# A change to a kernel

A Trainium2 kernel in raw Bass. Each change is traced through the code before it is run; then its result is given, and at the end why.

## The inputs

From the reference program:

~~~python
kernel_name = 'mk_vit_tower_cls_d1_tok_img256_r4_722f26'
~~~

The reference program's inputs, by name, type and shape:

~~~text
x: float32 [4, 64, 128, 64]
cls_tok: float32 [1, 1, 64]
L0_tok_W: float32 [64, 1152]
L0_attn_Wq: float32 [64, 64]
L0_attn_bq: float32 [64]
L0_attn_Wk: float32 [64, 64]
L0_attn_bk: float32 [64]
L0_attn_Wv: float32 [64, 64]
L0_attn_bv: float32 [64]
L0_attn_beta: float32 [2]
L0_ffn_Wg: float32 [64, 8]
L0_ffn_bg: float32 [8]
L0_ffn_W1: float32 [8, 64, 256]
L0_ffn_b1: float32 [8, 256]
L0_ffn_W2: float32 [8, 256, 64]
L0_ffn_b2: float32 [8, 64]
~~~

## The kernel

This version passes the check below. Parts that the changes do not touch are left out, as marked.

~~~python
from contextlib import ExitStack
import numpy as np
import concourse.bass as bass
from concourse import mybir
F32 = mybir.dt.float32
F16 = mybir.dt.float16
ALU = mybir.AluOpType
ACT = mybir.ActivationFunctionType
AX_X = mybir.AxisListType.X
B, C, T, V = 4, 64, 128, 64
PATCH, STRIDE = 16, 8
NP = T // STRIDE
NBLK = NP + 1
NF = 2 * (PATCH // 2 + 1)
D = 64
SEQ = V * NP
TILES = SEQ // 128
ALL = B * TILES + 1
CLS = B * SEQ
COLS = CLS + B
E, H = 8, 256
# ... lines 22 to 25 left out
GATE_STEPS = 14
CROWS = 3 * TILES
PERIODS = (24.0, 720.0)
XB = NBLK * 4 * V
# ... lines 30 to 32 left out
def build(nc, x, cls_tok, wf, wqk, wv, beta, wg, bg, w1, b1, w2, b2,
          dft, ident, qtab, ktab, negmask, before, sel, out):
    ctx = ExitStack()
    with ctx:
        def sb(name, shape, dt=F32):
            return ctx.enter_context(nc.sbuf_tensor(name, shape, dt))
        def sem(name):
            return ctx.enter_context(nc.semaphore(name))
        xs = sb("xs", [128, B * XB])
        def later(first, n):
            assert first + n <= B * XB
            return xs[:, first:first + n]
        AD, AE = ALL * D, ALL * E * E
# ... lines 46 to 52 stand in the diff
        wcur = later(own + AD + 2 * AE, AD // 2).bitcast(F16).rearrange("p (t g e) -> p t g e", g=2, e=32)
        esum = later(own + 2 * AD + 2 * AE, SEQ)
        eterm = later(own + 2 * AD + 2 * AE + SEQ, SEQ)
        esplit = eterm.bitcast(F16).rearrange("p (g n) -> p g n", g=2)
        ic = sb("ic", [128, 2 * 128])
        ident32 = ic[:, 0:128]
        ident16 = sb("ident16", [128, 128], F16)
# ... lines 60 to 63 left out
        FH = parts[:, :].bitcast(F16)
        fold = sb("fold", [128, D])
        fold16 = sb("fold16", [128, D], F16)
        wp_sb = sb("wp_sb", [128, 3 * D])
        WPh = sb("WPh", [128, 3 * D], F16)
        WPl = sb("WPl", [128, 3 * D], F16)
        bp_sb = sb("bp_sb", [128, 3 * D])
        bias16 = sb("bias16", [128, 3 * D], F16)
        ones16 = sb("ones16", [128, 512], F16)
        h_tok = sb("h_tok", [128, B * TILES + 1, D])
# ... lines 74 to 76 left out
        nt16 = sb("nt16", [128, TILES + 1, 2 * D], F16)
# ... lines 78 to 80 left out
        xT = sb("xT", [128, SEQ], F16)
        QA = sb("QA", [128, COLS], F16)
# ... lines 83 to 88 stand in the diff
        qcol = sb("qcol", [128, 2])
        Vh = sb("Vh", [128, B * TILES, D + 1], F16)
        Vl = sb("Vl", [128, B * TILES, D + 1], F16)
        Vc = sb("Vc", [CROWS, D + 1])
        vch = sb("vch", [CROWS, D + 1], F16)
        vcl = sb("vcl", [CROWS, D + 1], F16)
        own_hi = sb("own_hi", [CROWS, TILES], F16)
        vsel_lo = sb("vsel_lo", [CROWS, TILES, D + 1], F16)
        vsel = sb("vsel", [CROWS, TILES, D + 1], F16)
        ckey = sb("ckey", [128, 2, TILES])
        ckey16 = sb("ckey16", [128, CROWS], F16)
        ckeyT = sb("ckeyT", [CROWS, 128], F16)
        Pz32 = sb("Pz32", [128, B * TILES])
        Pzh = sb("Pzh", [128, B * 33], F16)
        Pzl = sb("Pzl", [128, B * 33], F16)
        Pzc = sb("Pzc", [1, B])
        mpart = sb("mpart", [128, TILES, 3])
        mneg = sb("mneg", [128, TILES], F16)
        mcls = sb("mcls", [128, 4])
        rden = sb("rden", [128, TILES])
        FA = sb("FA", [128, CLS + 128], F16)
        w1f = sb("w1f", [128, COLS // 2])
        WA = sb("WA", [128, E * H], F16)
# ... lines 112 to 122 stand in the diff
        bg_sb = sb("bg_sb", [128, E])
        before_sb = sb("before_sb", [128, E * E])
# ... lines 125 to 134 left out
        scls = sb("scls", [B, D])
        rcls = sb("rcls", [B, 1])
        ps = ctx.enter_context(nc.psum_tensor("ps", [128, 8, 512], F32))
        def banks(first, count=1):
            return ps[:, first:first + count, :].rearrange("p b n -> p (b n)")
        x_landed = [sem(f"x_landed{b}") for b in range(B)]
        x0_first = sem("x0_first")
        padded = sem("padded")
        emb_w_landed = sem("emb_w_landed")
        ident_landed = sem("ident_landed")
# ... lines 145 to 148 left out
        ffn_w_landed = sem("ffn_w_landed")
        gate_w_landed = sem("gate_w_landed")
        stored = sem("stored")
# ... lines 152 to 160 left out
        w1_lo = sem("w1_lo")
# ... lines 162 to 233 left out
        cq_acc = sem("cq_acc")
        cq_recip = sem("cq_recip")
# ... lines 236 to 242 stand in the diff
        b2_lo = sem("b2_lo")
        n2_T = sem("n2_T")
        f_hi = sem("f_hi")
# ... lines 246 to 249 left out
        gate_step = sem("gate_step")
# ... lines 251 to 253 left out
        wT_copied = sem("wT_copied")
        hid_done = sem("hid_done")
# ... lines 256 to 263 stand in the diff
        sum_lo = sem("sum_lo")
        fold_done = sem("fold_done")
        tokens_done = sem("tokens_done")
# ... lines 267 to 270 left out
        ocls_step = sem("ocls_step")
        PART_RING, P_RING, SCORE_RING, HID_RING = 4, 2, 2, 8
        ORDER = (("class", 0, 1, "key", 2, 3, 4, 5, 6, 7, "row"), (0, 1, 2, 3, 4, 5, 6, 7, "row"))
        def side(b, what, bank):
            if what == "key":
                b += 1
            if b == 0:
                return 1
            return 2 + (b - 1) * len(ORDER[bank]) + (ORDER[bank].index(what) if b < B else 0)
        PAIRS = E // 2
        def tile_count(c):
            return TILES if c < B else 1
        def tiles_of(c):
            return slice(c * TILES, c * TILES + tile_count(c))
        def tokens_of(c):
            return slice(c * SEQ, c * SEQ + 128 * tile_count(c))
        def wT_count(c):
            return SEQ if c < B else B
        def wT_cols(c):
            return slice(c * SEQ, c * SEQ + wT_count(c))
# ... lines 291 to 298 left out
        LOW_ON_VECTOR = {(0, 7), (1, 7), (2, 7), (3, 3), (3, 4), (3, 5), (3, 6), (3, 7)}
        def low_of(b, t):
# ... lines 301 to 306 stand in the diff
        def outputs_of(x):
            return x // 2 - HID_RING // 2
# ... lines 309 to 320 left out
        def load_half(engine, b, h):
            to = xs[64 * h:64 * h + 64, b * XB:(b + 1) * XB].rearrange("p (j n) -> p j n", n=4 * V)
            src = x[b].rearrange("c (j h q) v -> h c j (q v)", h=2, q=4)[h]
            if b == 0:
                engine.dma_start(to[:, 0:FIRST, :], src[:, 0:FIRST, :]).then_inc(x0_first, 16)
                engine.dma_start(to[:, FIRST:NP, :], src[:, FIRST:NP, :]).then_inc(x_landed[b], 16)
            else:
                engine.dma_start(to[:, 0:NP, :], src).then_inc(x_landed[b], 16)
        def blocks_of(b):
            return xs[:, b * XB:(b + 1) * XB].rearrange("p (j q v) -> p j q v", q=4, v=V)
        def last_step(b):
            return blocks_of(b)[64:128, NP - 1, 3:4, :].broadcast_to([64, 4, V])
        def norm_banks(k):
            return banks(6 if k == B else 4, 2)
# ... lines 335 to 350 left out
        def _(sp):
            sp.dma_start(wf_sb[:, :, :], wf.rearrange("p (r n) -> p r n", n=128)).then_inc(emb_w_landed, 16)
            load_half(sp, 0, 0)
            for g in range(2):
                sp.dma_start(wp_sb[64 * g:64 * g + 64, 0:2 * D], wqk[0:D, :]).then_inc(proj_w_landed, 16)
                sp.dma_start(wp_sb[64 * g:64 * g + 64, 2 * D:3 * D], wv[0:D, :]).then_inc(proj_w_landed, 16)
            sp.wait_ge(bias_cleared, 1)
            for g in range(2):
                sp.dma_start(bp_sb[32 * g:32 * g + 1, 0:2 * D], wqk[D:D + 1, :]).then_inc(proj_w_landed, 16)
                sp.dma_start(bp_sb[32 * g:32 * g + 1, 2 * D:3 * D], wv[D:D + 1, :]).then_inc(proj_w_landed, 16)
            for b in range(1, B):
                load_half(sp, b, 0)
            for b in range(B):
                sp.dma_start(KA[64:128, b * SEQ:(b + 1) * SEQ], ktab[:, 0:SEQ]).then_inc(ktab_landed, 16)
            sp.dma_start(KA[64:128, CLS:COLS], ktab[:, SEQ:SEQ + B]).then_inc(ktab_landed, 16)
            w1_d = w1.rearrange("e d h -> d e h")
            for g in range(2):
                sp.dma_start(w1f[64 * g:64 * g + 64, 0:E * H].rearrange("p (e h) -> p e h", e=E), w1_d).then_inc(ffn_w_landed, 16)
            sp.dma_start(w2_sb[:, :, :], w2.rearrange("e (j p) d -> p (e j) d", p=128)).then_inc(ffn_w_landed, 16)
            sp.dma_start(b1_sb[:, :], b1).then_inc(ffn_w_landed, 16)
# ... lines 371 to 377 stand in the diff
            sp.dma_start(before_sb[:, :], before.broadcast_to([128, E * E])).then_inc(gate_w_landed, 16)
            for b in range(1, B):
                part = slice(b * SEQ, (b + 1) * SEQ)
                sp.wait_ge(q_hi, b + 2)
# ... lines 382 to 391 stand in the diff
                             h_tok[:, (B - 1) * TILES + 4 * k:(B - 1) * TILES + 4 * k + 4, :]).then_inc(stored, 16)
            sp.wait_ge(stored, 16 * (B + 2))
        @block.scalar
        def _(act):
# ... lines 396 to 399 left out
            act.dma_start(h_tok[0:CROWS, B * TILES, :], cls_tok[0].broadcast_to([CROWS, D])).then_inc(cls_landed, 16)
# ... lines 401 to 405 left out
            for o, m, summed in G_PARTS:
                nc.scalar.activation(G[64:128, :, :, o:o + m], summed(1), ACT.Copy).then_inc(emb_w_ready, 1)
# ... lines 408 to 410 left out
            def copy_parts(b):
                act.wait_ge(emb_done, b + 1)
                by_token = parts_of(b).rearrange("p (v n) -> p n v", n=NP)
                nc.scalar.activation(by_token, ps[:, b % 2, :].rearrange("p (n v) -> p n v", n=NP), ACT.Copy).then_inc(parts_copied, 1)
# ... lines 415 to 420 left out
            def take_tokens(b):
                act.wait_ge(tok_done, b + 1)
                nc.scalar.activation(h_tok[:, b * TILES:(b + 1) * TILES, :].rearrange("p (h j) d -> p j h d", h=2), summed_tokens(b, 0), ACT.Copy).then_inc(tok_copied, 1)
            def split_high(b):
                act.wait_ge(n1_scaled, b + 1)
                nc.scalar.activation(nt16[:, 0:TILES, 0:D], n32[:, 0:TILES, :], ACT.Copy).then_inc(n1_hi, 1)
            def take_transposed(k, n):
                act.wait_ge(norm_T, k + 1)
                nc.scalar.activation(xT[:, 0:n], norm_banks(k)[:, 0:n], ACT.Copy).then_inc(xT_copied, 1)
            def project_queries_hi(k, cols, n):
                act.wait_ge(qk_done, k + 1)
                nc.scalar.activation(QB[0:64, cols], banks(6, 2)[0:64, 0:n], ACT.Copy, scale=QSCALE / WSCALE).then_inc(q_hi, 1)
            def project_keys_hi(k, cols, n):
                act.wait_ge(qk_done, k + 1)
                nc.scalar.activation(KB[64:128, cols], banks(6, 2)[64:128, 0:n], ACT.Copy, scale=1 / WSCALE).then_inc(k_hi, 1)
            def project_hi(k, cols, n):
                project_queries_hi(k, cols, n)
                project_keys_hi(k, cols, n)
            def project_hi_again(k, cols):
                act.wait_ge(q_hi, k + 1)
                nc.scalar.activation(QA[0:64, cols], QB[0:64, cols], ACT.Copy).then_inc(hi_again, 1)
                act.wait_ge(k_hi, k + 1)
                nc.scalar.activation(KA[0:64, cols], KB[64:128, cols], ACT.Copy).then_inc(hi_again, 1)
            def values_hi(b):
                act.wait_ge(v_done, b + 2)
                nc.scalar.activation(Vh[:, b * TILES:(b + 1) * TILES, 0:D], ps[:, value_bank(b), :].rearrange("p (t d) -> p t d", d=D),
                                     ACT.Copy, scale=1 / WSCALE).then_inc(v_hi, 1)
# ... lines 448 to 452 left out
            nc.scalar.activation(WPh[:, :], wp_sb[:, :], ACT.Copy, scale=WSCALE).then_inc(proj_w_hi, 1)
            nc.scalar.activation(bias16[:, :], bp_sb[:, :], ACT.Copy, scale=WSCALE).then_inc(proj_w_hi, 1)
            take_transposed(0, CROWS)
            project_hi(0, slice(CLS, COLS), B)
            project_hi_again(0, slice(CLS, COLS))
            act.wait_ge(v_done, 1)
            nc.scalar.activation(Vc[:, 0:D], ps[0:CROWS, 4, 0:D], ACT.Copy, scale=1 / WSCALE).then_inc(v_hi, 1)
            copy_parts(0)
            load_half(act, 3, 1)
            square_first(0)
# ... lines 463 to 469 stand in the diff
                act.wait_ge(b2_landed, 32)
                nc.scalar.activation(B2A[:, :], b2f[:, :], ACT.Copy).then_inc(b2_hi, 1)
# ... lines 472 to 483 left out
            def row_of_maxima(b):
                for k in range(2):
                    act.wait_ge(side_full[k], side(b, "row", k))
                    row, bank = row_of(b, k)
                    nc.scalar.activation(QA[64:65, b * SEQ + 512 * k:b * SEQ + 512 * k + 512], ps[row:row + 1, bank, :],
                                         ACT.Copy).then_inc(side_free[k], 1)
# ... lines 490 to 492 left out
            def exponentials(b):
                for t in range(TILES):
                    act.wait_ge(score_done, b * TILES + t + 1)
                    act.wait_ge(hi_used, b * TILES + t + 1)
                    nc.scalar.activation(Phi[:, t % PART_RING, :], banks(2 * (t % 2), 2), ACT.Exp).then_inc(phi_done, 1)
# ... lines 498 to 509 left out
                    if b * TILES + t >= P_RING:
                        act.wait_ge(*low_of(*divmod(b * TILES + t - P_RING, TILES)))
                    nc.scalar.activation(P32[:, t % P_RING, :], banks(2 * (t % 2), 2), ACT.Exp).then_inc(exp_done, 1)
# ... lines 513 to 530 left out
                nc.scalar.activation(Pzc[:, :], ps[0:1, 6, B * TILES:B * TILES + B], ACT.Exp).then_inc(cq_exp, 1)
            def take_norm(c):
# ... lines 533 to 549 stand in the diff
            class_key(0)
            for b in range(B):
                exponentials(b)
            def gelu(b, x):
                n = tile_at(x % HT)
                act.wait_ge(hid_done, b * HT + x + 1)
                if not (b == 0 and x < HID_RING):
                    before = outputs_of(x)
                    act.wait_ge(pair_done if before % 2 else first_done, b * PAIRS + before // 2 + 1)
                nc.scalar.activation(hid(x), banks(2 * (x % 2), 2), ACT.Gelu,
                                     bias=b1_sb[:, n:n + 1], scale=1.0 / WSCALE).then_inc(gelu_done, 1)
            def beside(b, u):
                if b == 0:
                    if u == 1:
# ... lines 564 to 571 stand in the diff
                if u == 0 and b == 1:
                    take_weights(1)
# ... lines 574 to 580 left out
                    take_norm(B)
                elif u == 4 and b == B - 1:
# ... lines 583 to 590 stand in the diff
            for b in range(B):
                for u in range(HT // 2):
# ... lines 593 to 596 left out
            act.wait_ge(ocls_step, 4)
            act.dma_start(out[:, 0, :], h_tok[0:B, B * TILES, :]).then_inc(stored, 16)
        @block.vector
        def _(dve):
            nc.vector.memset(h_tok[:, B * TILES, :], 0.0).then_inc(clstok_cleared, 1)
# ... lines 602 to 607 left out
            nc.vector.tensor_copy(ident16[:, :], ic[:, 0:128]).then_inc(ident16_set, 1)
# ... lines 609 to 624 left out
            def norm_centre(k, src, rows, tiles):
# ... lines 626 to 628 left out
                nc.vector.scalar_tensor_tensor(centred[r, s, :], spread(stats[r, 0, s], [rows, tiles, D]), -1.0 / D, src,
                                               ALU.mult, ALU.add).then_inc(ln_centred, 1)
# ... lines 631 to 634 left out
            def norm_scale(k, rows, tiles, to):
                r, s = slice(0, rows), slice(0, tiles)
                dve.wait_ge(ln_rstd, k + 1)
                nc.vector.tensor_tensor(to, centred[r, s, :], spread(stats[r, 4, s], [rows, tiles, D]), ALU.mult).then_inc(ln_done, 1)
# ... lines 639 to 648 left out
            nc.vector.scalar_tensor_tensor(WPl[:, :], wp_sb[:, :], WSCALE, WPh[:, :], ALU.mult, ALU.subtract).then_inc(proj_w_lo, 1)
            nc.vector.scalar_tensor_tensor(bias16[32:64, :], bp_sb[32:64, :], WSCALE, bias16[32:64, :], ALU.mult, ALU.subtract).then_inc(proj_w_lo, 1)
            dve.wait_ge(aug_landed, 48)
            nc.vector.tensor_scalar(qtab_sb[96:128, :], qtab_sb[96:128, :], qcol[96:128, 0:1], None, ALU.mult).then_inc(qaug_scaled, 1)
# ... lines 653 to 655 left out
            nc.vector.scalar_tensor_tensor(QA[96:128, 0:SEQ], qhi[96:128, 0:SEQ], qcol[96:128, 1:2],
                                           qtab_sb[96:128, 0:SEQ], ALU.mult, ALU.add).then_inc(qaug_ready, 1)
            nc.vector.scalar_tensor_tensor(QA[96:128, CLS:COLS], qhi[96:128, SEQ:SEQ + B], qcol[96:128, 1:2],
                                           qtab_sb[96:128, SEQ:SEQ + B], ALU.mult, ALU.add).then_inc(qaug_ready, 1)
# ... lines 660 to 662 left out
            def first_hi_again():
# ... lines 664 to 666 left out
                nc.vector.tensor_copy(KA[0:64, 0:SEQ], KB[64:128, 0:SEQ]).then_inc(hi_first, 1)
            def project_queries_low(k, cols, n):
                dve.wait_ge(q_hi, k + 1)
                nc.vector.scalar_tensor_tensor(QB[64:128, cols], banks(6, 2)[0:64, 0:n], QSCALE / WSCALE, QB[0:64, cols],
                                               ALU.mult, ALU.subtract).then_inc(q_lo, 1)
            def project_keys_low(k, cols, n):
                dve.wait_ge(k_hi, k + 1)
                nc.vector.scalar_tensor_tensor(KB[0:64, cols], banks(6, 2)[64:128, 0:n], 1 / WSCALE, KB[64:128, cols],
                                               ALU.mult, ALU.subtract).then_inc(k_lo, 1)
# ... lines 676 to 678 left out
            def third_values_hi():
                dve.wait_ge(v_done, B)
                nc.vector.tensor_scalar(Vh[:, (B - 2) * TILES:(B - 1) * TILES, 0:D], ps[:, value_bank(B - 2), :].rearrange("p (t d) -> p t d", d=D),
                                        1 / WSCALE, None, ALU.mult).then_inc(v_hi_third, 1)
            def values_low(b):
# ... lines 684 to 688 left out
                nc.vector.scalar_tensor_tensor(Vl[:, tiles, 0:D], ps[:, value_bank(b), :].rearrange("p (t d) -> p t d", d=D), 1 / WSCALE,
                                               Vh[:, tiles, 0:D], ALU.mult, ALU.subtract).then_inc(v_lo, 1)
# ... lines 691 to 693 left out
            def scale_first(b):
# ... lines 695 to 697 left out
                nc.vector.tensor_tensor(by_half(n32[:, 0:TILES, :]), summed_tokens(b, 1), rstd, ALU.mult).then_inc(n1_scaled, 1)
# ... lines 699 to 701 left out
            def scale_last():
                dve.wait_ge(n1_rstd, B)
                nc.vector.tensor_tensor(n32[:, 0:TILES, :], centred[:, 0:TILES, :], spread(stats[:, 4, 0:TILES], [128, TILES, D]),
                                        ALU.mult).then_inc(n1_scaled, 1)
# ... lines 706 to 766 left out
            def split_class_key(b):
                dve.wait_ge(ckey_exp, b + 1)
                nc.vector.tensor_copy(ckey16[:, 0:2 * TILES].rearrange("p (r t) -> p r t", r=2),
                                      ckey[:, 1, :].unsqueeze(1).broadcast_to([128, 2, TILES])).then_inc(ckey_hi, 1)
                dve.wait_ge(ckey_hi, b + 1)
                nc.vector.tensor_tensor(ckey16[:, 2 * TILES:CROWS], ckey[:, 1, :], ckey16[:, 0:TILES], ALU.subtract).then_inc(ckey_lo, 1)
# ... lines 773 to 779 left out
            def normalise(b):
# ... lines 781 to 784 left out
                for i in range(TILES):
                    tokens = h_tok[:, b * TILES + i, :]
                    last = nc.vector.scalar_tensor_tensor(tokens, sums[:, i // 4, i % 4, 0:D], rden[:, i:i + 1], tokens, ALU.mult, ALU.add)
# ... lines 788 to 799 left out
            def norm_again(c):
                dve.wait_ge(f_hi, c + 1)
                nc.vector.tensor_copy(FH[64:128, 512 * c:512 * c + 512], FA[0:64, c * SEQ + 512:(c + 1) * SEQ]).then_inc(f_again, 1)
            def step(q, i, ins):
                ins.then_inc(gate_step, 1)
                dve.wait_ge(gate_step, GATE_STEPS * q + i)
# ... lines 806 to 823 left out
            def gate_weights(q):
# ... lines 825 to 834 left out
                nc.vector.tensor_copy(wcur[:, s, 0, 0:E], weights[:, s, :]).then_inc(w_ready, 1)
                dve.wait_ge(w_ready, 2 * q + 1)
                nc.vector.tensor_tensor(wcur[:, s, 1, 0:E], weights[:, s, :], wcur[:, s, 0, 0:E], ALU.subtract).then_inc(w_ready, 1)
# ... lines 838 to 842 left out
            def low_parts(b, first, last):
                for t in range(first, last):
                    if (b, t) in LOW_ON_VECTOR:
                        low_part(b, t)
# ... lines 847 to 851 left out
            split_class_key(0)
# ... lines 853 to 857 left out
            for b in range(B - 1):
# ... lines 859 to 871 left out
                if b == 0:
                    split_low(3)
# ... lines 874 to 881 stand in the diff
            class_row_maxima()
            class_key_rows(B - 1)
            norm_variance(N2, 128, TILES)
            low_parts(B - 1, 3, 5)
            second_scale(0)
            low_parts(B - 1, 5, 7)
            norm_again(0)
            low_parts(B - 1, 7, TILES)
# ... lines 890 to 894 left out
            mine = h_tok[0:B, B * TILES, :]
# ... lines 896 to 898 left out
            nc.vector.scalar_tensor_tensor(mine, ps[0:B, 7, 0:D], rcls[:, :], mine, ALU.mult, ALU.add).then_inc(cq_added, 1)
            gate_weights(0)
            norm_variance(N2 + 1, 128, TILES)
            def split_sum(b):
                dve.wait_ge(sum_ready, (b + 1) * (PAIRS - 1))
                nc.vector.tensor_copy(esplit[:, 0, :], esum).then_inc(sum_hi, 1)
                dve.wait_ge(sum_hi, b + 1)
                nc.vector.tensor_tensor(esplit[:, 1, :], esum, esplit[:, 0, :], ALU.subtract).then_inc(sum_lo, 1)
            def add_tokens(b):
                tokens = h_tok[:, b * TILES:(b + 1) * TILES, :]
                dve.wait_ge(fold_done, b + 1)
                nc.vector.tensor_tensor(tokens, ps[:, 6, :].rearrange("p (t d) -> p t d", d=D), tokens, ALU.add).then_inc(tokens_done, 1)
            def class_bias():
                dve.wait_ge(hcls_done, 1)
                nc.vector.scalar_tensor_tensor(hcls[:, :, :], ps[:, 7, 0:HT * B].rearrange("p (n c) -> p n c", c=B), 1.0 / WSCALE,
                                               b1_sb[:, :].unsqueeze(2).broadcast_to([128, HT, B]), ALU.mult, ALU.add).then_inc(hcls_biased, 1)
            def class_token():
                dve.wait_ge(ocls_done, 1)
                nc.vector.tensor_tensor(ocls[:, :, :], ps[0:B, 7, :].rearrange("p (e d) -> p e d", d=D),
                                        weights[0:B, B * TILES, :].unsqueeze(2).broadcast_to([B, E, D]), ALU.mult).then_inc(ocls_step, 1)
                nc.vector.tensor_tensor(mine, ps[0:B, 6, 0:D], mine, ALU.add).then_inc(ocls_step, 1)
                dve.wait_ge(ocls_step, 2)
                nc.vector.tensor_reduce(scls[:, :], ocls[:, :, :].rearrange("p e d -> p d e"), AX_X, ALU.add).then_inc(ocls_step, 1)
# ... lines 922 to 928 stand in the diff
                elif p == 1 and b:
                    dve.wait_ge(fold_done, b)
                elif p > 1:
# ... lines 932 to 938 stand in the diff
                        second_scale(1)
                        second_centre(2)
# ... lines 941 to 970 left out
            for b in range(B):
                for u in range(HT // 2):
                    if u == 0 and b:
                        term(b - 1, PAIRS - 1)
# ... lines 975 to 981 left out
                        split_sum(b - 1)
                    beside(b, u)
# ... lines 984 to 995 stand in the diff
                tokens = h_tok[:, (B - 1) * TILES + 4 * k:(B - 1) * TILES + 4 * k + 4, :]
                dve.wait_ge(fold_done, B + k)
                nc.vector.tensor_tensor(tokens, ps[:, 6 + k, 256 * k:256 * k + 256].rearrange("p (t d) -> p t d", d=D), tokens,
                                        ALU.add).then_inc(tokens_done, 1)
        @block.gpsimd
        def _(pool):
# ... lines 1002 to 1026 left out
            nc.gpsimd.tensor_tensor(own_hi[:, :], ident16[0:CROWS, 0:TILES], ident16[0:CROWS, 2 * TILES:CROWS], ALU.add).then_inc(vc_own, 1)
# ... lines 1028 to 1031 left out
            nc.gpsimd.tensor_tensor(vsel[:, :, :], own_hi[:, :].unsqueeze(2).broadcast_to(by_tile),
                                    vch[:, :].unsqueeze(1).broadcast_to(by_tile), ALU.mult).then_inc(vc_spread, 1)
            pool.wait_ge(vc_lo, 1)
            nc.gpsimd.tensor_tensor(vsel_lo[:, :, :], ident16[0:CROWS, TILES:2 * TILES].unsqueeze(2).broadcast_to(by_tile),
                                    vcl[:, :].unsqueeze(1).broadcast_to(by_tile), ALU.mult).then_inc(vc_spread, 1)
# ... lines 1037 to 1041 left out
            for k in range(0, E * H, 512):
                part = slice(k, k + 512)
                nc.gpsimd.tensor_scalar(w1f[:, part], w1f[:, part], WSCALE, None, ALU.mult).then_inc(w1_scaled, 1)
            for k in range(0, E * H, 512):
                part = slice(k, k + 512)
                pool.wait_ge(w1_scaled, k // 512 + 1)
                nc.gpsimd.tensor_tensor(WB[:, part], w1f[:, part], WA[:, part], ALU.subtract).then_inc(w1_lo, 1)
            def split_gate_weights():
                pool.wait_ge(w1_hi, 2)
                nc.gpsimd.tensor_scalar(wgf[:, :], wgf[:, :], WSCALE, None, ALU.mult).then_inc(gate_w_scaled, 1)
                pool.wait_ge(gate_w_scaled, 1)
                nc.gpsimd.tensor_tensor(GB[:, :], wgf[:, :], GA[:, :], ALU.subtract).then_inc(gate_w_lo, 1)
                pool.wait_ge(b2_hi, 1)
                nc.gpsimd.tensor_tensor(B2B[:, :], b2f[:, :], B2A[:, :], ALU.subtract).then_inc(b2_lo, 1)
# ... lines 1056 to 1066 stand in the diff
                        continue
                    pool.wait_ge(exp_done, b * TILES + t + 1 + SCORE_RING)
                    pool.wait_ge(lo_used, b * TILES + t + 1)
                    nc.gpsimd.tensor_tensor(Plo[:, t % PART_RING, :], P32[:, t % P_RING, :], Phi[:, t % PART_RING, :],
                                            ALU.subtract).then_inc(plo_done, 1)
            def gate_power(q):
                s = GATE_PARTS[q]
                pool.wait_ge(gate_step, GATE_STEPS * q + 9)
                nc.gpsimd.tensor_tensor(csum[:, 1, s], euler[:, 0:s.stop - s.start], csum[:, 0, s], ALU.pow).then_inc(gate_exp, 1)
            low_parts(0, 0, 2)
# ... lines 1077 to 1087 stand in the diff
            gate_power(0)
            rstd(N2 + 1, 128, TILES)
            def add_term(b, p):
                pool.wait_ge(term_ready, 2 * (b * PAIRS + p + 1))
                nc.gpsimd.tensor_tensor(esum, esum, eterm, ALU.add).then_inc(sum_ready, 1)
# ... lines 1093 to 1096 left out
            for b in range(1, B):
                add_term(b - 1, PAIRS - 1)
# ... lines 1099 to 1101 left out
                for p in range(1, PAIRS - 1):
                    add_term(b, p)
        @block.tensor
        def _(pe):
# ... lines 1106 to 1155 left out
            def project_queries_keys(k, n):
# ... lines 1157 to 1160 left out
                for c in range(0, n, 512):
                    m = min(512, n - c)
                    to = ps[:, 6 + c // 512, 0:m]
# ... lines 1164 to 1167 left out
            def project_values(k, tiles, rows):
# ... lines 1169 to 1173 left out
                for i in range(tiles):
                    to = ps[0:rows, value_bank(k - 1), D * i:D * i + D]
# ... lines 1176 to 1239 left out
            def cols(b, t, n):
                return bass.ds(b * SEQ + t, n)
# ... lines 1242 to 1263 left out
            def class_key_row_turn(b):
# ... lines 1265 to 1268 left out
                nc.tensor.matmul(ps[0:CROWS, 6, 0:128], ckey16[:, :], ident16[:, :], start=True, stop=True).then_inc(side_full[0], 1)
# ... lines 1270 to 1293 left out
            def values_low(b, t):
                pe.wait_ge(*low_of(b, t))
# ... lines 1296 to 1371 left out
            def transposed_norm(c):
                pe.wait_ge(n2_lo, min(c, B - 1) + 1)
                for i in range(tile_count(c)):
                    last = nc.tensor.matmul(banks(6, 2)[:, 128 * i:128 * i + 128], nt16[:, i if c < B else TILES, :], ident16[:, :], start=True, stop=True)
                last.then_inc(n2_T, 1)
            def gate(q):
                pe.wait_ge(gate_w_lo, 1)
                pe.wait_ge(f_hi, q + 1)
                s = GATE_PARTS[q]
                for i in range(s.start, s.stop):
                    at = E * (i - s.start)
                    for g, W in enumerate((GA, GB)):
                        last = nc.tensor.matmul(ps[:, gate_bank(q), at:at + E], FA[:, 128 * i:128 * i + 128], W[:, :], start=(g == 0), stop=(g == 1))
                last.then_inc(gate_done, 1)
# ... lines 1386 to 1391 stand in the diff
            def class_rows():
                pe.wait_ge(v_lo, B)
                pe.wait_ge(side_free[1], side(B - 1, "row", 1))
                for b in range(B):
                    for k in range(2):
                        last = nc.tensor.matmul(ps[32 * b:32 * b + 1, 6 + k, :], QA[:, CLS + b:CLS + b + 1], KA[:, b * SEQ + 512 * k:b * SEQ + 512 * k + 512],
                                                start=True, stop=True)
                last.then_inc(side_full[0], 1)
            def class_scores():
                pe.wait_ge(mcls_ready, B)
                for u in range(B * TILES):
                    for g, (KX, QX) in enumerate(((KA, QA), (KB, QB))):
                        nc.tensor.matmul(ps[:, 6, u:u + 1], KX[:, 128 * u:128 * u + 128], QX[:, CLS + u // TILES:CLS + u // TILES + 1],
                                         start=(g == 0), stop=(g == 1))
                for g, (KX, QX) in enumerate(((KA, QA), (KB, QB))):
                    last = nc.tensor.matmul(ps[0:1, 6, B * TILES:B * TILES + B], KX[:, CLS:CLS + 1], QX[:, CLS:COLS], start=(g == 0), stop=(g == 1))
# ... lines 1408 to 1416 left out
            def class_hidden():
                for n in range(HT):
                    for g, W in enumerate((WA, WB)):
                        last = nc.tensor.matmul(ps[:, 7, B * n:B * n + B], W[:, 128 * n:128 * n + 128], FA[:, CLS:COLS], start=(g == 0), stop=(g == 1))
                last.then_inc(hcls_done, 1)
            def class_outputs():
# ... lines 1423 to 1429 stand in the diff
                last.then_inc(ocls_done, 1)
            pe.sem_inc(hi_used, PART_RING)
# ... lines 1432 to 1441 left out
            scores(0, 1)
            def hidden(b, u):
# ... lines 1444 to 1450 stand in the diff
                for o in range(2):
                    if b + u > 0:
                        pe.wait_ge(gelu_done, b * HT + 2 * u + o - 1)
                    for k in range(2):
                        nc.tensor.matmul(ps[:, 2 * o + k, :], WA[:, at[o]:at[o] + 128], FA[:, cols(bb, 512 * k, 512)], start=True, stop=False)
                for o in range(2):
                    nc.tensor.matmul(ps[:, 2 * o, :], WB[0:64, at[o]:at[o] + 128], FA[0:64, cols(bb, 0, 512)], start=False, stop=True)
# ... lines 1458 to 1460 left out
            def outputs(b, u):
# ... lines 1462 to 1464 left out
                for k in range(2):
                    if u % 2 == 0 and not b == u == 0:
                        pe.wait_ge(term_ready, 2 * (b * PAIRS + u // 2 - 1) + k + 1)
# ... lines 1468 to 1470 left out
                                                start=(u % 2 == 0), stop=(u % 2 == 1))
                if u % 2 == 1:
# ... lines 1473 to 1482 stand in the diff
                    if b < B - 1:
                        for g in range(2):
# ... lines 1485 to 1492 stand in the diff
                    class_sums()
# ... lines 1494 to 1570 stand in the diff
                        hidden(b, u + 1)
                    if b == 0:
# ... lines 1573 to 1584 left out
                    if b == 1 and u == 0:
                        pe.wait_ge(wT_copied, 2)
                        transposed_norm(2)
            for b in range(B):
                attend(b)
# ... lines 1590 to 1596 stand in the diff
def _tables():
    f, p = np.arange(PATCH // 2 + 1)[:, None], np.arange(PATCH)[None, :]
# ... lines 1599 to 1613 left out
    before = (np.arange(E)[None, :] < np.arange(E)[:, None]).astype(np.float32).reshape(1, E * E)
    sel = np.zeros((128, E // 2, 128), np.float16)
    for e in range(E):
        for g in range(2):
            sel[32 * g + e, e // 2, 64 * (e % 2):64 * (e % 2) + 64] = 1
    return {"sel": sel.reshape(128, -1), "dft": dft.astype(np.float32), "ident": np.eye(128, dtype=np.float32), "qtab": qtab, "ktab": ktab,
# ... lines 1620 to 1650 left out
~~~

## The check

Each version is built for the chip and then run in the instruction-level simulator with its race detector on. The run must end, and the outputs must be finite and agree with the reference within bounds. A version can fail by a data race, a semaphore race, a deadlock, NaN or inf, wrong values, a read of memory that it has not written, or a refusal by the build. The simulator fills memory that was never written with NaN and refuses most reads of bytes that still belong to an earlier tile.

## Change 1, to the kernel above

~~~diff
--- before.py
+++ after.py
@@ -46,7 +46,6 @@
         P32 = later(4 * SEQ, 2 * SEQ).rearrange("p (r n) -> p r n", r=2)
         Phi, Plo = (later(2 * SEQ * k, 2 * SEQ).bitcast(F16).rearrange("p (r n) -> p r n", r=4) for k in range(2))
         hid_first = later(0, 4 * SEQ).rearrange("p (r n) -> p r n", r=4)
-        wspread = later(4 * SEQ, 2 * SEQ).rearrange("p (r n) -> p r n", r=2)
         own = 6 * SEQ
         diff = later(own + AD, AE).rearrange("p (t e f) -> p t e f", e=E, f=E)
         equal = later(own + AD + AE, AE).rearrange("p (t e f) -> p t e f", e=E, f=E)
@@ -83,6 +82,7 @@
         QB = sb("QB", [128, COLS], F16)
         KA = sb("KA", [128, COLS], F16)
         KB = sb("KB", [128, COLS], F16)
+        wide = [t[:, 0:4 * SEQ].bitcast(F32).rearrange("p (r n) -> p r n", r=2) for t in (KA, KB)]
         hid_more = [t[:, 0:4 * SEQ].bitcast(F32).rearrange("p (r n) -> p r n", r=2) for t in (QA, QB)]
         qtab_sb = sb("qtab_sb", [128, SEQ + B])
         qhi = sb("qhi", [128, SEQ + B], F16)
@@ -112,11 +112,11 @@
         WB = sb("WB", [128, E * H], F16)
         w2_sb = sb("w2_sb", [128, HT, D])
         b1_sb = sb("b1_sb", [128, HT])
-        wT = w1f[:, :].bitcast(F16)
+        wT = w1f[0:64, :].bitcast(F16)
+        wrow = w1f[64:64 + E, 0:2 * SEQ].rearrange("p (r n) -> p r n", r=2)
         b2f = sb("b2f", [128, D])
         B2A = sb("B2A", [128, D], F16)
         B2B = sb("B2B", [128, D], F16)
-        sel_sb = sb("sel_sb", [128, E // 2, 128], F16)
         wgf = sb("wgf", [128, E])
         GA = sb("GA", [128, E], F16)
         GB = sb("GB", [128, E], F16)
@@ -236,7 +236,6 @@
         cq_added = sem("cq_added")
         clstok_cleared = sem("clstok_cleared")
         wcur_cleared = sem("wcur_cleared")
-        wT_cleared = sem("wT_cleared")
         b2_cleared = sem("b2_cleared")
         b2_landed = sem("b2_landed")
         b2_hi = sem("b2_hi")
@@ -256,8 +255,8 @@
         gelu_done = sem("gelu_done")
         first_done = sem("first_done")
         pair_done = sem("pair_done")
-        spread_done = sem("spread_done")
-        spread_copied = sem("spread_copied")
+        rows_copied = sem("rows_copied")
+        spread_landed = sem("spread_landed")
         term_ready = sem("term_ready")
         sum_ready = sem("sum_ready")
         sum_hi = sem("sum_hi")
@@ -301,6 +300,8 @@
             n = b * TILES + t + 1
             by_vector = sum(divmod(k, TILES) in LOW_ON_VECTOR for k in range(n))
             return (plo_vector, by_vector) if (b, t) in LOW_ON_VECTOR else (plo_done, n - by_vector)
+        def wspread(p):
+            return wide[p // 2][:, p % 2, :]
         def hid(x):
             r = (x + 4) % HID_RING
             return hid_first[:, r, :] if r < 4 else hid_more[r // 2 - 2][:, r % 2, :]
@@ -371,7 +372,6 @@
             sp.wait_ge(b2_cleared, 1)
             for g in range(2):
                 sp.dma_start(b2f[32 * g:32 * g + E, :], b2).then_inc(b2_landed, 16)
-            sp.dma_start(sel_sb[:, :, :], sel.rearrange("p (a m) -> p a m", m=128)).then_inc(ffn_w_landed, 16)
             for g in range(2):
                 sp.dma_start(wgf[64 * g:64 * g + 64, :], wg).then_inc(gate_w_landed, 16)
             sp.dma_start(bg_sb[:, :], bg.rearrange("(a e) -> a e", a=1).broadcast_to([128, E])).then_inc(gate_w_landed, 16)
@@ -382,10 +382,22 @@
                 sp.dma_start(QA[0:64, part], QB[0:64, part]).then_inc(hi_moved[b - 1], 16)
                 sp.wait_ge(k_hi, b + 2)
                 sp.dma_start(KA[0:64, part], KB[64:128, part]).then_inc(hi_moved[b - 1], 16)
-            with sp.Fori(0, B - 1) as b:
+            def spread_weights(b):
+                sp.wait_ge(rows_copied, b + 1)
+                for p in range(PAIRS):
+                    if b:
+                        sp.wait_ge(term_ready, 2 * ((b - 1) * PAIRS + p + 1))
+                    for o in range(2):
+                        e = 2 * p + o
+                        sp.dma_start(wspread(p)[64 * o:64 * o + 64, :], wrow[e:e + 1, b % 2, :].broadcast_to([64, SEQ])).then_inc(spread_landed, 16)
+            def store(b):
                 sp.wait_ge(tokens_done, b + 1)
-                sp.dma_start(out[bass.ds(b, 1), 1:SEQ + 1, :].rearrange("a (i p) d -> p (a i) d", p=128),
-                             h_tok[:, bass.ds(b * TILES, TILES), :]).then_inc(stored, 16)
+                sp.dma_start(out[b, 1:SEQ + 1, :].rearrange("(i p) d -> p i d", p=128),
+                             h_tok[:, b * TILES:(b + 1) * TILES, :]).then_inc(stored, 16)
+            spread_weights(0)
+            for b in range(B - 1):
+                spread_weights(b + 1)
+                store(b)
             for k in range(2):
                 sp.wait_ge(tokens_done, B + k)
                 sp.dma_start(out[B - 1, 1 + 512 * k:513 + 512 * k, :].rearrange("(i p) d -> p i d", p=128),
@@ -463,7 +475,7 @@
             take_tokens(0)
             split_high(0)
             def split_weights():
-                act.wait_ge(ffn_w_landed, 80)
+                act.wait_ge(ffn_w_landed, 64)
                 nc.scalar.activation(WA[:, :], w1f[:, 0:E * H], ACT.Copy, scale=WSCALE).then_inc(w1_hi, 1)
                 act.wait_ge(gate_w_landed, 64)
                 nc.scalar.activation(GA[:, :], wgf[:, :], ACT.Copy, scale=WSCALE).then_inc(w1_hi, 1)
@@ -533,17 +545,15 @@
                 act.wait_ge(n2_T, c + 1)
                 nc.scalar.activation(FA[:, tokens_of(c)], banks(6, 2)[:, 0:128 * tile_count(c)], ACT.Copy).then_inc(f_hi, 1)
             def take_weights(c):
-                act.wait_ge(wT_cleared, 2)
                 act.wait_ge(wT_done, c + 1)
-                nc.scalar.activation(wT[0:64, wT_cols(c)], banks(6, 2)[0:64, 0:wT_count(c)], ACT.Copy).then_inc(wT_copied, 1)
+                if c < B:
+                    if c > 1:
+                        act.wait_ge(spread_landed, 32 * PAIRS * (c - 1))
+                    nc.scalar.activation(wrow[:, c % 2, :], banks(6, 2)[64:64 + E, :], ACT.Copy).then_inc(rows_copied, 1)
+                nc.scalar.activation(wT[:, wT_cols(c)], banks(6, 2)[0:64, 0:wT_count(c)], ACT.Copy).then_inc(wT_copied, 1)
             def class_gelu():
                 act.wait_ge(hcls_biased, 1)
                 nc.scalar.activation(hcls[:, :, :], hcls[:, :, :], ACT.Gelu).then_inc(hcls_gelu, 1)
-            def copy_spread(b, p):
-                act.wait_ge(spread_done, b * PAIRS + p + 1)
-                if not (b == 0 and p < 2):
-                    act.wait_ge(term_ready, 2 * (b * PAIRS + p - 1))
-                nc.scalar.activation(wspread[:, p % 2, :], banks(6, 2), ACT.Copy).then_inc(spread_copied, 1)
             act.sem_inc(exp_done, SCORE_RING)
             row_of_maxima(0)
             project_queries_hi(B - 1, batch_cols(B - 2), SEQ)
@@ -564,8 +574,6 @@
                         take_weights(0)
                     elif u == 3:
                         take_norm(1)
-                    if u in (2, 4, 6, 7):
-                        copy_spread(0, min(u // 2 - 1, 2) if u < 7 else 3)
                     if u == 2:
                         square(N2 + 2, 128, TILES)
                     return
@@ -583,8 +591,6 @@
                     take_weights(B)
                 elif u == 6 and b < B - 1:
                     take_weights(b + 1)
-                if u % 2 == 1:
-                    copy_spread(b, u // 2)
             gelu(0, 0)
             gelu(0, 1)
             square(N2 + 1, 128, TILES)
@@ -874,8 +880,8 @@
                 if b + 2 < B:
                     class_key(b + 2)
                     tile_maxima(b + 2, 0, 1)
+                split_class_key(b + 1)
                 low_parts(b, TILES - 1, TILES)
-                split_class_key(b + 1)
             values_low(3)
             normalise(B - 2)
             second_centre(0)
@@ -922,7 +928,7 @@
                 dve.wait_ge(ocls_step, 3)
                 nc.vector.tensor_tensor(mine, mine, scls[:, :], ALU.add).then_inc(ocls_step, 1)
             def term(b, p):
-                dve.wait_ge(spread_copied, b * PAIRS + p + 1)
+                dve.wait_ge(spread_landed, 32 * (b * PAIRS + p + 1))
                 dve.wait_ge(pair_done, b * PAIRS + p + 1)
                 if p == 0 and b:
                     dve.wait_ge(sum_lo, b)
@@ -932,7 +938,7 @@
                     dve.wait_ge(sum_ready, b * (PAIRS - 1) + p - 1)
                 for k in range(2):
                     part = slice(512 * k, 512 * k + 512)
-                    nc.vector.tensor_tensor((eterm if p else esum)[:, part], ps[:, 4 + k, :], wspread[:, p % 2, part], ALU.mult).then_inc(term_ready, 1)
+                    nc.vector.tensor_tensor((eterm if p else esum)[:, part], ps[:, 4 + k, :], wspread(p)[:, part], ALU.mult).then_inc(term_ready, 1)
             def beside(b, u):
                 if b == 0:
                     if u == 0:
@@ -984,12 +990,12 @@
                     if u == 1 and 0 < b < B - 1:
                         split_sum(b - 1)
             p = PAIRS - 1
-            dve.wait_ge(spread_copied, B * PAIRS)
+            dve.wait_ge(spread_landed, 32 * B * PAIRS)
             dve.wait_ge(pair_done, B * PAIRS)
             dve.wait_ge(sum_ready, B * p - 1)
             for k in range(2):
                 part = slice(512 * k, 512 * k + 512)
-                nc.vector.tensor_tensor(eterm[:, part], ps[:, 4 + k, :], wspread[:, p % 2, part], ALU.mult).then_inc(term_ready, 1)
+                nc.vector.tensor_tensor(eterm[:, part], ps[:, 4 + k, :], wspread(p)[:, part], ALU.mult).then_inc(term_ready, 1)
                 dve.wait_ge(term_ready, 2 * B * PAIRS - 1 + k)
                 nc.vector.tensor_tensor(esum[:, part], esum[:, part], eterm[:, part], ALU.add).then_inc(sum_ready, 1)
             for k in range(2):
@@ -1056,11 +1062,6 @@
             def clear_weights():
                 pool.wait_ge(emb_done, B)
                 nc.gpsimd.memset(wcur, 0.0).then_inc(wcur_cleared, 1)
-            def clear_transposed(k):
-                pool.wait_ge(w1_lo, 4)
-                pool.wait_ge(*low_of(k + 1, TILES - 2))
-                nc.gpsimd.memset(wT[64:128, 2050 * k:2050 * k + 2050], 0.0).then_inc(wT_cleared, 1)
-                pool.wait_ge(wT_cleared, k + 1)
             def low_parts(b, first, last):
                 for t in range(first, last):
                     if (b, t) in LOW_ON_VECTOR:
@@ -1077,11 +1078,11 @@
             split_gate_weights()
             low_parts(0, 2, 3)
             first_rstd(3)
-            low_parts(0, 3, TILES)
+            low_parts(0, 3, 4)
+            clear_weights()
+            low_parts(0, 4, TILES)
             for b in range(1, B - 1):
                 low_parts(b, 0, TILES)
-                clear_transposed(b - 1)
-            clear_weights()
             low_parts(B - 1, 0, 3)
             rstd(N2, 128, TILES)
             low_parts(B - 1, 3, TILES)
@@ -1386,6 +1387,9 @@
             def transposed_weights(c):
                 pe.wait_ge(w_ready, 2 * c + 2)
                 for i in range(tile_count(c)):
+                    for g in range(2 if c < B else 0):
+                        nc.tensor.matmul(banks(6, 2)[64:64 + E, 128 * i:128 * i + 128], wcur[:, c * TILES + i, g, 0:E], ident16[:, :],
+                                         start=(g == 0), stop=(g == 1))
                     last = nc.tensor.matmul(banks(6, 2)[0:64, 128 * i:128 * i + 128],
                                             wcur[:, c * TILES + i, :, :].rearrange("p g e -> p (g e)"), ident16[:, :], start=True, stop=True)
                 last.then_inc(wT_done, 1)
@@ -1423,7 +1427,7 @@
                 pe.wait_ge(hcls_gelu, 1)
                 pe.wait_ge(b2_lo, 1)
                 for g, W in enumerate((B2A, B2B)):
-                    nc.tensor.matmul(ps[0:B, 6, 0:D], wT[:, CLS:COLS], W[:, :], start=(g == 0), stop=(g == 1))
+                    nc.tensor.matmul(ps[0:B, 6, 0:D], wT[:, CLS:COLS], W[0:64, :], start=(g == 0), stop=(g == 1))
                 for e in range(E):
                     for j in range(2):
                         last = nc.tensor.matmul(ps[0:B, 7, D * e:D * e + D], hcls[:, 2 * e + j, :], w2_sb[:, 2 * e + j, :], start=(j == 0), stop=(j == 1))
@@ -1444,7 +1448,7 @@
                 bb = b + 2 * u // HT
                 at = [128 * tile_at((2 * u + o) % HT) for o in range(2)]
                 if b == u == 0:
-                    pe.wait_ge(ffn_w_landed, 80)
+                    pe.wait_ge(ffn_w_landed, 64)
                     pe.wait_ge(w1_lo, 4)
                     pe.wait_ge(exp_done, B * TILES + SCORE_RING)
                 pe.wait_ge(f_again, bb + 1)
@@ -1473,10 +1477,6 @@
                     last.then_inc(pair_done, 1)
                 else:
                     last.then_inc(first_done, 1)
-            def spread_weights(b, p):
-                for k in range(2):
-                    last = nc.tensor.matmul(ps[:, 6 + k, :], sel_sb[:, p, :], wT[:, cols(b, 512 * k, 512)], start=True, stop=True)
-                last.then_inc(spread_done, 1)
             def fold_sum(b, tiles=range(TILES), bank=6):
                 for i in tiles:
                     to = ps[:, bank, D * i:D * i + D]
@@ -1485,8 +1485,8 @@
                             nc.tensor.matmul(to, esplit[:, g, 128 * i:128 * i + 128], fold16[:, :], start=(g == 0), stop=False)
                     else:
                         nc.tensor.matmul(to, esum[:, 128 * i:128 * i + 128], fold[:, :], start=True, stop=False)
-                    nc.tensor.matmul(to, wT[:, cols(b, 128 * i, 128)], B2A[:, :], start=False, stop=False)
-                    last = nc.tensor.matmul(to, wT[:, cols(b, 128 * i, 128)], B2B[:, :], start=False, stop=True)
+                    nc.tensor.matmul(to, wT[:, cols(b, 128 * i, 128)], B2A[0:64, :], start=False, stop=False)
+                    last = nc.tensor.matmul(to, wT[:, cols(b, 128 * i, 128)], B2B[0:64, :], start=False, stop=True)
                 last.then_inc(fold_done, 1)
             def beside_first(u):
                 if u == 0:
@@ -1494,77 +1494,51 @@
                 elif u == 1:
                     pe.wait_ge(cq_added, 1)
                     transposed_weights(0)
-                elif u == 2:
+                elif u == 3:
                     pe.wait_ge(wT_copied, 1)
-                    spread_weights(0, 0)
-                elif u == 3:
-                    pe.wait_ge(spread_copied, 1)
                     transposed_norm(1)
-                elif u == 4:
+                elif u == 5:
                     pe.wait_ge(f_hi, 2)
-                    spread_weights(0, 1)
-                elif u == 5:
-                    pe.wait_ge(spread_copied, 2)
                     gate(1)
-                elif u == 6:
-                    pe.wait_ge(gate_step, GATE_STEPS + 1)
-                    spread_weights(0, 2)
-                elif u == 7:
-                    pe.wait_ge(spread_copied, 3)
-                    spread_weights(0, 3)
             def beside_experts(b, u):
                 c = b + 1
-                if u % 2 == 0:
-                    pe.wait_ge(spread_copied, b * PAIRS + u // 2)
                 if u == 0:
                     if b == 1:
                         transposed_weights(1)
-                    elif c < B:
-                        transposed_norm(c)
                     else:
-                        gate(B)
-                elif u == 1:
+                        pe.wait_ge(wT_copied, b + 1)
+                        if c < B:
+                            transposed_norm(c)
+                        else:
+                            gate(B)
+                elif u == 2:
+                    pe.wait_ge(sum_lo, b)
                     if c < B:
                         pe.wait_ge(f_hi, c + 1)
                     else:
                         pe.wait_ge(gate_step, GATE_STEPS * B + 1)
-                    spread_weights(b, 0)
-                elif u == 2:
-                    pe.wait_ge(sum_lo, b)
                     fold_sum(b - 1)
                     if c < B:
                         gate(c)
                     else:
                         class_hidden()
-                elif u == 3:
+                elif u == 4 and b >= B - 2:
                     pe.wait_ge(tokens_done, b)
                     if c < B:
                         pe.wait_ge(gate_step, GATE_STEPS * c + 1)
+                        transposed_norm(B)
                     else:
                         pe.wait_ge(hcls_biased, 1)
-                    spread_weights(b, 1)
-                elif u == 4:
-                    if b == B - 2:
-                        transposed_norm(B)
-                    elif b == B - 1:
                         transposed_weights(B)
-                elif u == 5:
-                    if b == B - 2:
-                        pe.wait_ge(f_hi, B + 1)
-                    elif b == B - 1:
-                        pe.wait_ge(wT_copied, B + 1)
-                    spread_weights(b, 2)
                 elif u == 6:
+                    pe.wait_ge(tokens_done, b)
                     if c < B:
+                        if b == B - 2:
+                            pe.wait_ge(f_hi, B + 1)
                         transposed_weights(c)
                     else:
+                        pe.wait_ge(wT_copied, B + 1)
                         class_outputs()
-                else:
-                    if c < B:
-                        pe.wait_ge(wT_copied, c + 1)
-                    else:
-                        pe.wait_ge(ocls_step, 2)
-                    spread_weights(b, 3)
             def experts(b):
                 for u in range(HT // 2):
                     if u + 1 < HT // 2 or b < B - 1:
@@ -1590,7 +1564,7 @@
             for b in range(B):
                 experts(b)
             outputs(B - 1, HT // 2 - 1)
-            pe.wait_ge(spread_copied, B * PAIRS)
+            pe.wait_ge(ocls_step, 2)
             for k in range(2):
                 pe.wait_ge(sum_ready, B * (PAIRS - 1) + k)
                 fold_sum(B - 1, range(4 * k, 4 * k + 4), 6 + k)
~~~

### Trace

1. Hunks in order.
- The `wspread` view in `xs` goes. `wide` (KA, KB as f32) comes in.
- `wT` becomes partitions 0-63 of `w1f`, and `wrow` partitions 64-71. `sel_sb` goes.
- `wT_cleared`, `spread_done`, `spread_copied` go; `rows_copied`, `spread_landed` come. `wspread(p)` becomes a function.
- SP loses the `sel_sb` load, gains `spread_weights`, and its stores are unrolled. `ffn_w_landed` waits go from 80 to 64.
- ACT: `take_weights` also fills `wrow`; `copy_spread` goes.
- DVE: `split_class_key(b + 1)` moves ahead of the last low part; `term` waits on `spread_landed`.
- Pool: `clear_transposed` goes and `clear_weights` moves earlier.
- PE: extra matmuls at PSUM partitions 64-71 in banks 6-7, 64-row B2 operands, and a new schedule beside the experts.

2. Shapes. KA is [128, 4100] f16; `0:4096` seen as f32 is 2048 words, so r=2 rows of 1024. `wspread(0)`, `(1)` are in KA and `(2)`, `(3)` in KB. `w1f` has 2050 f32 columns, so `wT` is [64, 4100] f16 and `wrow` is [8, 2, 1024] in columns 0-2047. The two share no partition. SBUF use falls with `sel_sb` gone, so space closes.

3. Does a spread DMA overwrite KA while attention still reads it? SP waits `rows_copied >= 1`. ACT raises that after `wT_done >= 1`. PE raises that after `pe.wait_ge(cq_added, 1)`, behind `class_rows` and `class_scores` on its in-order queue, the last printed readers. That chain closes it.

4. Is `w1f` overwritten before its split? The old guard sat in `clear_transposed`. `hidden(0, 0)` still holds `pe.wait_ge(w1_lo, 4)` ahead of `transposed_weights(0)`, and ACT waits `wT_done`, so the Pool reads are over. WA was made earlier on ACT, and WB reads WA, so it is finished too.

5. Extra matmuls: lhsT `wcur[:, tile, g, 0:E]` is 128x8 f16, rhs `ident16` is 128x128, output `[64:72, 128*i:...]`. The groups of tile i are g=0 start and g=1 stop, back to back. `first_mm` clears only the quadrant 64-95 of the bank, as the Trainium skill's PSUM page gives the zero region, while the `[0:64]` transpose touches quadrants 0 and 1. High plus low rebuilds the weight. ACT copies 8 partitions from 64 to 64. Legal and correct.

6. Is `wT` still correct without clearing 64-127? All readers now use `wT[:, ...]` with 64 rows and `B2A[0:64]`, `B2B[0:64]`. Rows 0-7 and 32-39 hold the high and low weights; the rest are zeros from `memset(wcur, 0.0)`. The memset now follows `first_rstd(3)` and still waits `emb_done >= B`. `wcur` starts at 6144+2112+4224 = 12480 in `xs`, so batch 3's embedding is the printed hazard and that wait covers it.

7. `ffn_w_landed`: two w1 copies, w2 and b1 give 64, the full total. `gate_w_landed` remains 64.

8. PSUM banks 6-7 under the new schedule. u=3 of batch 0 waits `wT_copied 1`, u=5 waits `f_hi 2`. For b=1, u=0 needs `w_ready 4`; u=2 waits `f_hi 3` before the fold; u=6 waits `tokens_done 1`. For b=3: u=0 `wT_copied 4`; u=2 `gate_step 57`; u=4 `tokens_done 3` and `hcls_biased`; u=6 `wT_copied 5`; the final fold waits `ocls_step 2`. Each earlier read is covered.

9. Waiting cycles. SP: spread(0), spread(1), store(0), spread(2), store(1), and so on. spread(1) at p=3 waits `term_ready 8`, which batch 0 yields at the start of DVE's b=1. store(0) waits the fold at b=1, u=2, and spread(2) is needed only at b=2. ACT's `take_weights(2)` waits 128, the whole of spread(0). No printed cycle. The moved `split_class_key(b + 1)` waits `ckey_exp`, whose ACT position is left out; nothing printed shows a cycle.

10. The source `wrow[e:e+1, b % 2, :].broadcast_to([64, SEQ])` repeats an SBUF partition. The DMA page of the Trainium skill lets a source repeat, and destinations `[64*o:64*o+64]` are distinct. The e = 2p+o halves match the old selector.

11. What does each `spread_landed` wait prove? At b=0, `if b:` is false, so SP issues p=0,1,2,3 with no wait between them: eight DMAs, each `.then_inc(spread_landed, 16)`, total 128. DVE's `term(0, 0)` waits `spread_landed >= 32`, `term(0, 1)` 64, `term(0, 2)` 96. All eight can be in flight when DVE looks.

12. Can increments of p=1 meet the wait meant for p=0? The Trainium skill's DMA page says completion is not FIFO per issuing engine and that two DMAs in flight on one semaphore can fill each other's count; it asks for a semaphore per in-flight slot. The value 32 may thus consist of 10 from p=0, o=1 and several from p=1. Nothing in SP's stream waits for the first pair to land before the next pair goes out. The suspicion stands.

13. Do other waits close it? `pair_done` comes from PE and says nothing of the DMAs. The later batches repeat it: spread(1), p=0 is issued after `term_ready 2`, while spread(0), p=3 may be outstanding, so the wait for 128 in `term(0, 3)` and in `take_weights(2)` can be met by a new pair. Other multi-DMA counts printed differ: `ffn_w_landed 64`, `gate_w_landed 64`, `b2_landed 32` are full totals, and `hi_moved` is one semaphore per batch.

14. Weighing. Layout, arithmetic, PSUM schedule and reuse of KA and `w1f` close. The partial waits on `spread_landed` are ambiguous in program structure on every schedule. The data race on `wspread(0)` is the consequence, but the first complaint should name the semaphore wait. The forecast is a semaphore race at the first `term`; the remaining doubt is whether the detector orders DMAs of one queue.

Verdict before the run: it fails with a semaphore race (chance of passing: 24 in 100).

### Result

The version was refused by the build.

~~~text
ValueError: Cannot broadcast partition dimension for SBTensorHandle or PSumTensorHandle
  line 1622, in kernel: build(nc, out=out, **aps)
  line 351, in build: @block.sync
  line 397, in _: spread_weights(0)
  line 392, in spread_weights: sp.dma_start(wspread(p)[64 * o:64 * o + 64, :], wrow[e:e + 1, b % 2, :].broadcast_to([64, SEQ])).then_inc(spread_landed, 16)
~~~

## Trying a fix

The build refuses the source `wrow[e:e + 1, b % 2, :].broadcast_to([64, SEQ])`: `wrow` is an SBUF view of `w1f`, dim 0 is its partition, and one partition cannot be stretched to 64. Step 10 took repeated source elements for enough. The printed broadcasts over dim 0 that load constants, `before`, `bg` and `cls_tok`, start from DRAM. So the rows must pass through DRAM: rows 1 to 128 of `out[b]` hold exactly 8 * 1024 words until `store(b)` overwrites them. One DMA writes them, its own semaphore is awaited, and eight DMAs broadcast from there. That keeps the spreading on DMA. Separately, steps 11 to 13 hold: shared `spread_landed` lets pairs fill each other's counts. One semaphore per pair mends that, and ACT now waits for `rows_stored`.

~~~diff
--- before.py
+++ after.py
@@ -257,5 +257,6 @@
         pair_done = sem("pair_done")
         rows_copied = sem("rows_copied")
-        spread_landed = sem("spread_landed")
+        rows_stored = sem("rows_stored")
+        spread_landed = [sem(f"spread_landed{p}") for p in range(E // 2)]
         term_ready = sem("term_ready")
         sum_ready = sem("sum_ready")
@@ -385,4 +386,7 @@
             def spread_weights(b):
                 sp.wait_ge(rows_copied, b + 1)
+                rows = out[b, 1:1 + E * SEQ // D, :].rearrange("(e n) d -> e (n d)", e=E)
+                sp.dma_start(rows, wrow[:, b % 2, :]).then_inc(rows_stored, 16)
+                sp.wait_ge(rows_stored, 16 * (b + 1))
                 for p in range(PAIRS):
                     if b:
@@ -390,5 +394,5 @@
                     for o in range(2):
                         e = 2 * p + o
-                        sp.dma_start(wspread(p)[64 * o:64 * o + 64, :], wrow[e:e + 1, b % 2, :].broadcast_to([64, SEQ])).then_inc(spread_landed, 16)
+                        sp.dma_start(wspread(p)[64 * o:64 * o + 64, :], rows[e:e + 1, :].broadcast_to([64, SEQ])).then_inc(spread_landed[p], 16)
             def store(b):
                 sp.wait_ge(tokens_done, b + 1)
@@ -549,5 +553,5 @@
                 if c < B:
                     if c > 1:
-                        act.wait_ge(spread_landed, 32 * PAIRS * (c - 1))
+                        act.wait_ge(rows_stored, 16 * (c - 1))
                     nc.scalar.activation(wrow[:, c % 2, :], banks(6, 2)[64:64 + E, :], ACT.Copy).then_inc(rows_copied, 1)
                 nc.scalar.activation(wT[:, wT_cols(c)], banks(6, 2)[0:64, 0:wT_count(c)], ACT.Copy).then_inc(wT_copied, 1)
@@ -929,5 +933,5 @@
                 nc.vector.tensor_tensor(mine, mine, scls[:, :], ALU.add).then_inc(ocls_step, 1)
             def term(b, p):
-                dve.wait_ge(spread_landed, 32 * (b * PAIRS + p + 1))
+                dve.wait_ge(spread_landed[p], 32 * (b + 1))
                 dve.wait_ge(pair_done, b * PAIRS + p + 1)
                 if p == 0 and b:
@@ -991,5 +995,5 @@
                         split_sum(b - 1)
             p = PAIRS - 1
-            dve.wait_ge(spread_landed, 32 * B * PAIRS)
+            dve.wait_ge(spread_landed[p], 32 * B)
             dve.wait_ge(pair_done, B * PAIRS)
             dve.wait_ge(sum_ready, B * p - 1)
~~~

The broadcast now starts from DRAM, in the form used for `bg`. Each pair's count is whole: its next DMAs follow `term_ready`, which follows the wait. `rows_stored` grows only after SP has awaited the previous count. `store(b)` follows `tokens_done`, hence every term that read the spread rows. The risks are four further semaphores, reading an output tensor as scratch, and a fault in left-out parts that the early refusal hid. The printed orders close, so passing is likelier. Chance of passing: 73 in 100.

The patched version passed the check.

The run confirms that widening the SBUF row caused the refusal, and the patch cures it, though nothing was run on a chip. "So the rows must pass through DRAM" is too strong: the message forbids only widening dim 0. The patch gives up the direct copy from `wrow`, adding a DRAM write and SP's wait on `rows_stored`. Splitting `spread_landed` was not run alone, so no run proves that part needed.

## Why change 1 failed

In SBUF dim 0 of an operand is its partitions, as the Trainium skill's SBUF page says, and the builder does not broadcast it. Before the change no such operand was needed: matmuls with `sel_sb` spread the rows of `wT` over the partitions, and the printed SBUF broadcasts kept dim 0, as `own_hi[:, :].unsqueeze(2).broadcast_to(by_tile)` does.

On a chip. The build refuses this version, so no program exists and nothing reaches a chip.

The trace in hindsight. Step 10 went wrong. It quoted `broadcast_to([64, SEQ])`, saw that it "repeats an SBUF partition", and closed on the DMA page's line that a source may repeat. That line allows repeated elements; whether the builder accepts an SBUF view widened in dim 0 is another question. The shape [1, 1024] against [64, 1024], beside printed SBUF broadcasts that keep dim 0, showed a new kind of operand.

Steps 11 to 13 hold as a reading of the code: among DMA increments of 16 like these, one that a wait did not count is safe only when it is ordered after the wait or after the increments that it counted, and the one `spread_landed` gave neither. No run reached it, so step 14's forecast of a semaphore race named the wrong first complaint. In the patched version each pair increments `spread_landed[p]`, `term` waits `32 * (b + 1)` there, and SP's `term_ready` wait keeps the next pair for that p behind the term that used the last.

Step 6 is loose: `wcur`, columns 12480 to 13535, overlaps batch 2's block, which ends before 13056, as well as batch 3's. `emb_done >= B` covers both.

To carry over. When a change broadcasts an SBUF or PSUM view, in a DMA or in any other instruction, compare its dim 0 before and after `broadcast_to`. The other dims of such a view may be widened, but the builder refuses to widen its partition dimension; a DRAM source has no such dimension.
